# A first full raw-Bass kernel for the macaron block: two routed mixture-of-experts passes around sliding-window attention, hand-synchronised over five engines

A Trainium2 kernel in raw Bass, reviewed for correctness before it was run.

## The reference

~~~python
import numpy as np
import jax
import jax.numpy as jnp
def _softmax(x, axis=-1):
    return jax.nn.softmax(x, axis=axis)
def _gelu(x):
    return jax.nn.gelu(x, approximate=True)
def _silu(x):
    return jax.nn.silu(x)
def _sigmoid(x):
    return jax.nn.sigmoid(x)
def _layernorm(x, axis=-1, eps=1e-05):
    m = jnp.mean(x, axis=axis, keepdims=True)
    v = jnp.var(x, axis=axis, keepdims=True)
    return (x - m) / jnp.sqrt(v + eps)
def _scatter_add(tgt, idx, src, axis=0):
    return tgt.at[idx].add(src)
def _segment_sum(src, seg, n):
    return jax.ops.segment_sum(src, seg, n)
kernel_name = 'mk_macaron_d1_jaxref_r8_150ebf'
def setup_inputs(seed: int=0):
    np.random.seed(seed)
    _w = jnp.asarray
    def _L0_attn_setup():
        import jax, jax.numpy as jnp
        import numpy as np
        B, S, E = (2, 512, 128)
        H = 16
        W = 32
        def _chunk3(x):
            prev = jnp.pad(x[:, :-1], ((0, 0), (1, 0), (0, 0), (0, 0), (0, 0)))
            nxt = jnp.pad(x[:, 1:], ((0, 0), (0, 1), (0, 0), (0, 0), (0, 0)))
            return jnp.stack([prev, x, nxt], axis=-1)
        key = jax.random.key(seed)
        ks = jax.random.split(key, 4)
        hs = jax.random.normal(ks[0], (B, S, E), jnp.float32)
        def lin(k):
            kw, kb = jax.random.split(k)
            return (jax.random.normal(kw, (E, E), jnp.float32) * 0.02, jax.random.normal(kb, (E,), jnp.float32) * 0.02)
        Wq, bq = lin(ks[1])
        Wk, bk = lin(ks[2])
        Wv, bv = lin(ks[3])
        return {'hidden_states': hs, 'Wq': Wq, 'bq': bq, 'Wk': Wk, 'bk': bk, 'Wv': Wv, 'bv': bv}
    _L0_attn_in = _L0_attn_setup()
    def _L0_ffn_setup():
        import jax, jax.numpy as jnp
        import numpy as np
        D_MODEL = 128
        N_EXPERTS = 8
        TOP_K = 2
        HIDDEN = 4 * D_MODEL
        key = jax.random.key(seed)
        ks = jax.random.split(key, 6)
        B, S = (2, 256)
        x = jax.random.normal(ks[0], (B, S, D_MODEL), dtype=jnp.float32)
        shared_w1 = jax.random.normal(ks[1], (HIDDEN, D_MODEL), dtype=jnp.float32) * 0.02
        shared_w2 = jax.random.normal(ks[2], (D_MODEL, HIDDEN), dtype=jnp.float32) * 0.02
        experts_w1 = jax.random.normal(ks[3], (N_EXPERTS, HIDDEN, D_MODEL), dtype=jnp.float32) * 0.02
        experts_w2 = jax.random.normal(ks[4], (N_EXPERTS, D_MODEL, HIDDEN), dtype=jnp.float32) * 0.02
        gate_w = jax.random.normal(ks[5], (N_EXPERTS, D_MODEL), dtype=jnp.float32) * 0.02
        return {'x': x, 'shared_w1': shared_w1, 'shared_w2': shared_w2, 'experts_w1': experts_w1, 'experts_w2': experts_w2, 'gate_w': gate_w}
    _L0_ffn_in = _L0_ffn_setup()
    _d = {'L0_attn_hidden_states': _L0_attn_in['hidden_states'], 'L0_attn_Wq': _L0_attn_in['Wq'], 'L0_attn_bq': _L0_attn_in['bq'], 'L0_attn_Wk': _L0_attn_in['Wk'], 'L0_attn_bk': _L0_attn_in['bk'], 'L0_attn_Wv': _L0_attn_in['Wv'], 'L0_attn_bv': _L0_attn_in['bv'], 'L0_ffn_shared_w1': _L0_ffn_in['shared_w1'], 'L0_ffn_shared_w2': _L0_ffn_in['shared_w2'], 'L0_ffn_experts_w1': _L0_ffn_in['experts_w1'], 'L0_ffn_experts_w2': _L0_ffn_in['experts_w2'], 'L0_ffn_gate_w': _L0_ffn_in['gate_w']}
    _x0 = _d['L0_attn_hidden_states']
    _d['L0_attn_hidden_states'] = jax.random.normal(jax.random.fold_in(jax.random.key(seed), 1), (2, 1024, 128), dtype=_x0.dtype)
    del _x0
    return _d
def reference(L0_attn_hidden_states, L0_attn_Wq, L0_attn_bq, L0_attn_Wk, L0_attn_bk, L0_attn_Wv, L0_attn_bv, L0_ffn_shared_w1, L0_ffn_shared_w2, L0_ffn_experts_w1, L0_ffn_experts_w2, L0_ffn_gate_w):
    def _L0_attn_ref(hidden_states, Wq, bq, Wk, bk, Wv, bv):
        import jax, jax.numpy as jnp
        import numpy as np
        B, S, E = (2, 512, 128)
        H = 16
        W = 32
        def _chunk3(x):
            prev = jnp.pad(x[:, :-1], ((0, 0), (1, 0), (0, 0), (0, 0), (0, 0)))
            nxt = jnp.pad(x[:, 1:], ((0, 0), (0, 1), (0, 0), (0, 0), (0, 0)))
            return jnp.stack([prev, x, nxt], axis=-1)
        b, s, e = hidden_states.shape
        h, w = (H, W)
        d = e // h
        nc = s // w
        q = (hidden_states @ Wq.T + bq) * (1.0 / np.sqrt(d))
        k = hidden_states @ Wk.T + bk
        v = hidden_states @ Wv.T + bv
        q = q.reshape(b, s, h, d)
        k = k.reshape(b, s, h, d)
        v = v.reshape(b, s, h, d)
        cq = q.reshape(b, nc, w, h, d)
        ck3 = _chunk3(k.reshape(b, nc, w, h, d))
        scores = jnp.einsum('bcxhd,bcyhde->bcxhey', cq, ck3).reshape(b, s, h, 3 * w)
        ii = jnp.arange(w)[:, None]
        cc = jnp.arange(w + 1)[None, :]
        beg_mask = cc < w - ii
        end_mask = cc >= w - ii
        neg_inf = jnp.array(-jnp.inf, scores.dtype)
        beg = jnp.where(beg_mask[None, :, None, :], neg_inf, scores[:, :w, :, :w + 1])
        scores = scores.at[:, :w, :, :w + 1].set(beg)
        end = jnp.where(end_mask[None, :, None, :], neg_inf, scores[:, s - w:, :, 3 * w - (w + 1):])
        scores = scores.at[:, s - w:, :, 3 * w - (w + 1):].set(end)
        probs = jax.nn.softmax(scores.astype(jnp.float32), axis=-1).astype(hidden_states.dtype)
        cp = probs.reshape(b, nc, w, h, 3, w)
        cv3 = _chunk3(v.reshape(b, nc, w, h, d))
        attn = jnp.einsum('bcwhpd,bcdhep->bcwhe', cp, cv3).reshape(b, s, h, d)
        return attn.reshape(b, s, e)
    def _L0_ffn_ref(x, shared_w1, shared_w2, experts_w1, experts_w2, gate_w):
        import jax, jax.numpy as jnp
        import numpy as np
        D_MODEL = 128
        N_EXPERTS = 8
        TOP_K = 2
        HIDDEN = 4 * D_MODEL
        B, S, D = x.shape
        T = B * S
        x_flat = x.reshape(T, D)
        shared = jnp.einsum('td,dh->th', x_flat, shared_w1.T)
        shared = jnp.einsum('th,hd->td', jax.nn.silu(shared), shared_w2.T)
        gate_logits = x_flat @ gate_w.T
        top_k_gates, top_k_idx = jax.lax.top_k(gate_logits, TOP_K)
        top_k_gates = jax.nn.softmax(top_k_gates, axis=1)
        gates = jnp.zeros((T, N_EXPERTS), dtype=x.dtype)
        gates = gates.at[jnp.arange(T)[:, None], top_k_idx].set(top_k_gates)
        h = jnp.einsum('td,ehd->teh', x_flat, experts_w1)
        expert_out = jnp.einsum('teh,edh->ted', jax.nn.silu(h), experts_w2)
        selected = jnp.einsum('ted,te->td', expert_out, gates)
        return (shared + selected).reshape(B, S, D)
    x = L0_attn_hidden_states
    x = x + 0.5 * _L0_ffn_ref(_layernorm(x, axis=-1), L0_ffn_shared_w1, L0_ffn_shared_w2, L0_ffn_experts_w1, L0_ffn_experts_w2, L0_ffn_gate_w)
    x = x + _L0_attn_ref(_layernorm(x, axis=-1), L0_attn_Wq, L0_attn_bq, L0_attn_Wk, L0_attn_bk, L0_attn_Wv, L0_attn_bv)
    x = x + 0.5 * _L0_ffn_ref(_layernorm(x, axis=-1), L0_ffn_shared_w1, L0_ffn_shared_w2, L0_ffn_experts_w1, L0_ffn_experts_w2, L0_ffn_gate_w)
    return x
_drawn_inputs = setup_inputs
def setup_inputs(seed=0):
    import zlib
    import numpy as np
    out = dict(_drawn_inputs(seed))
    spreads = {}
    factors = {'L0_attn_Wq': 8.0,
     'L0_attn_bq': 26.34,
     'L0_attn_Wk': 8.0,
     'L0_attn_bk': 64.0,
     'L0_attn_bv': 2.703}
    for name, (base, spread) in spreads.items():
        noise = np.random.default_rng([zlib.crc32(name.encode()), seed]).standard_normal(out[name].shape)
        drawn = base * np.exp(spread * noise) if base else spread * noise
        out[name] = jnp.asarray(drawn.astype(out[name].dtype))
    for name, factor in factors.items():
        out[name] = (out[name] * factor).astype(out[name].dtype)
    return out
~~~

## The kernel

A first version; none has passed the check yet.

The kernel computes half an MoE feed-forward, windowed attention and a second half feed-forward for two batches, all in fp32, with weights and residual stream held in SBUF. Routing computes top-2 experts and a slot for every token. Tokens are scattered into expert-sorted 128-row tiles in DRAM, 31 units (8 shared, 23 expert) run through a software pipeline, and the results are gathered back with their gates. Attention masks K per head group and spreads Q block-diagonally, so one matmul scores four heads for 32 queries, and a ones column in V gives the softmax denominator. The two batches are interleaved by `STAGES`, and every dependency is a counted semaphore.

~~~python
import numpy as np
import concourse.bass as bass
from concourse import mybir
from contextlib import ExitStack
P = 128
B, S, D = 2, 1024, 128
HID, NEXP = 512, 8
SHARED = NEXP
TILES = S // P
KCH = HID // P
SLOT_TILES = (2 * S + NEXP * (P - 1)) // P
UNITS = TILES + SLOT_TILES
HEADS, HD, W = 16, 8, 32
CHUNKS = S // W
CPB = P // W
HG = 4
KEYS = 3 * W
VG = W + 1
EPS = 1e-5
MASKED = -1.0e30
_WIDTHS = [("ident", P), ("tri", P), ("ones", P), ("sel", W), ("rep", P), ("beg", KEYS), ("end", KEYS),
           ("qmask", HG), ("gmask", HG), ("dmask", HG), ("rank", NEXP), ("cum", NEXP * NEXP), ("tile_no", SLOT_TILES),
           ("neg_half", TILES)]
CONST = {}
_at = 0
for _name, _w in _WIDTHS:
    CONST[_name] = (_at, _at + _w)
    _at += _w
NCONST = _at
def shape_constants():
    c = np.zeros((P, NCONST), np.float32)
    p = np.arange(P)
    def put(name, a):
        lo, hi = CONST[name]
        c[:, lo:hi] = np.asarray(a, np.float32).reshape(-1, hi - lo)
    put("ident", np.eye(P))
    put("tri", p[:, None] < p[None, :])
    put("ones", np.ones((P, P)))
    put("sel", (p[:, None] // HG) == np.arange(W)[None, :])
    put("rep", p[:, None] == (p[None, :] // HG))
    row, key = p[:, None] % W, np.arange(KEYS)[None, :]
    put("beg", np.where((key <= W) & (key < W - row), MASKED, 0.0))
    put("end", np.where((key >= 2 * W - 1) & (key - (2 * W - 1) >= W - row), MASKED, 0.0))
    inner = (p[:, None] % W) // HD == np.arange(HG)[None, :]
    put("qmask", inner * np.float32(1.0 / np.sqrt(HD)))
    put("gmask", p[:, None] // W == np.arange(HG)[None, :])
    put("dmask", p[:, None] % HG == np.arange(HG)[None, :])
    put("rank", np.tile(NEXP - np.arange(NEXP), (P, 1)))
    put("cum", np.tile((np.arange(NEXP)[None, :] <= np.arange(NEXP)[:, None]).ravel(), (P, 1)))
    put("tile_no", np.tile(np.arange(SLOT_TILES), (P, 1)))
    put("neg_half", np.full((P, TILES), -0.5))
    return c
def macaron_kernel(nc, x_in, consts, w1t, w2t, gate_wt, wqt, wkt, wvt, bqk, bv_rows, out):
    f32, i32 = mybir.dt.float32, mybir.dt.int32
    ALU, ACT, AX = mybir.AluOpType, mybir.ActivationFunctionType, mybir.AxisListType
    ctx = ExitStack()
    with ctx:
        def sb(name, shape, dt=f32):
            return ctx.enter_context(nc.sbuf_tensor(name, shape, dt))
        def sem(name):
            return ctx.enter_context(nc.semaphore(name))
        rows = [nc.dram_tensor(f"expert_rows{b}", (UNITS * P, D), f32).ap() for b in range(B)]
        yrows = [nc.dram_tensor(f"expert_out{b}", (UNITS * P, D), f32).ap() for b in range(B)]
        vpad = [nc.dram_tensor(f"v_padded{b}", (S + 2 * W, HG * VG), f32).ap() for b in range(B)]
        cst = sb("cst", [P, NCONST])
        def const(name):
            lo, hi = CONST[name]
            return cst[:, lo:hi]
        ident, tri, ones, sel, rep = (const(n) for n in ("ident", "tri", "ones", "sel", "rep"))
        x = sb("x", [P, B, TILES, D])
        xn = sb("xn", [P, B, TILES, D])
        xnt = sb("xnt", [P, B, TILES * P])
        w1 = sb("w1", [P, NEXP + 1, HID])
        w2 = sb("w2", [P, NEXP + 1, KCH, D])
        gw = sb("gw", [P, NEXP])
        wq, wk, wv = sb("wq", [P, D]), sb("wk", [P, D]), sb("wv", [P, D])
        bias = sb("bias", [P, 2])
        bv = sb("bv", [P, D])
        zero = sb("zero", [P, SLOT_TILES * D])
        stats = sb("stats", [P, TILES, 6])
        mv = sb("mv", [P, TILES, 2])
        vare = sb("vare", [P, TILES])
        rstd = sb("rstd", [P, TILES])
        logit = sb("logit", [P, TILES, NEXP])
        top = sb("top", [P, 2, TILES])
        hit = sb("hit", [P, TILES, NEXP])
        best = sb("best", [P, TILES])
        onehot = sb("onehot", [P, 2, TILES, NEXP])
        chosen = sb("chosen", [P, TILES + 1, NEXP])
        gap, egap = sb("gap", [P, TILES]), sb("egap", [P, TILES])
        rden = sb("rden", [P, TILES])
        gate = sb("gate", [P, B, 2, TILES])
        count = sb("count", [P, NEXP], i32)
        ntile = sb("ntile", [P, NEXP])
        ends8 = sb("ends8", [P, NEXP, NEXP])
        end_tile = sb("end_tile", [P, NEXP])
        base = sb("base", [P, NEXP])
        slot = sb("slot", [P, TILES, NEXP])
        slot2 = sb("slot2", [P, 2, TILES, NEXP])
        slotf = sb("slotf", [P, 2, TILES])
        slot_i = sb("slot_i", [P, B, 2, TILES], i32)
        passed = sb("passed", [1, SLOT_TILES, NEXP])
        tile_ef = sb("tile_ef", [1, SLOT_TILES])
        tile_e = sb("tile_e", [1, B, UNITS], i32)
        xrow = sb("xrow", [P, 4, D])
        xt = sb("xt", [P, 2, P])
        th = sb("th", [P, 2, HID])
        act = sb("act", [P, 2, HID])
        act_t = sb("act_t", [P, 2, KCH * P])
        yall = sb("yall", [P, B, UNITS, D])
        got = sb("got", [P, B, 2, TILES, D])
        kt = sb("kt", [P, HG, S + 2 * W])
        bkg = sb("bkg", [P, HG])
        vsb = sb("vsb", [P, TILES, HG, VG])
        vend = sb("vend", [W, HG, VG])
        vwin = sb("vwin", [KEYS, CHUNKS, HG * VG])
        qbd = sb("qbd", [P, 2, P * HG])
        mx = sb("mx", [P, 2, CPB])
        cen = sb("cen", [P, 2, CPB, KEYS])
        prob = sb("prob", [P, 2, CPB, KEYS])
        prob_t = sb("prob_t", [KEYS, 2, CPB * P])
        rsum = sb("rsum", [P, HG * CPB])
        rmask = sb("rmask", [P, HG * CPB, HG])
        omix = sb("omix", [P, HG * CPB, W])
        ps = ctx.enter_context(nc.psum_tensor("ps", [P, 8, 512], f32))
        misc = [6, 7]
        const_in, x_in_sem, w_in, qkv_in, zeroed = (sem(n) for n in ("const_in", "x_arrived", "w_in", "qkv_in", "zeroed"))
        zero_set, preset = sem("zero_set"), sem("preset")
        dve_step = sem("dve_step")
        vare_ready, rstd_ready, xn_ready = sem("vare_ready"), sem("rstd_ready"), sem("xn_ready")
        half_turned, half_copied = sem("half_turned"), sem("half_copied")
        logits_ready, chosen_ready, pos_ready = sem("logits_ready"), sem("chosen_ready"), sem("pos_ready")
        gap_ready, egap_ready, route_ready = sem("gap_ready"), sem("egap_ready"), sem("route_ready")
        xn_stored, scattered = sem("xn_stored"), sem("scattered")
        row_in = [sem(f"row_in{i}") for i in range(4)]
        xt_turned, xt_ready, h_ready, th_ready, act_ready = (sem(n) for n in ("xt_turned", "xt_ready", "h_ready", "th_ready", "act_ready"))
        act_turned, act_t_ready, y_ready, y_copied = (sem(n) for n in ("act_turned", "act_t_ready", "y_ready", "y_copied"))
        y_stored = [sem(f"y_stored{b}") for b in range(B)]
        gathered = [sem(f"gathered{b}") for b in range(B)]
        k_proj, k_ready, v_proj, v_ready, v_stored, vwin_in = (sem(n) for n in ("k_proj", "k_ready", "v_proj", "v_ready", "v_stored", "vwin_in"))
        q_proj, q_ready, s_ready, mx_ready, cen_ready, prob_ready = (sem(n) for n in ("q_proj", "q_ready", "s_ready", "mx_ready", "cen_ready", "prob_ready"))
        prob_turned, prob_t_ready, o_ready, omix_ready, sel_ready, x2_ready = (sem(n) for n in ("prob_turned", "prob_t_ready", "o_ready", "omix_ready", "sel_ready", "x2_ready"))
        rsum_ready, rmask_ready = sem("rsum_ready"), sem("rmask_ready")
        bkg_ready = sem("bkg_ready")
        x_done, stored = sem("x_done"), sem("stored")
        STAGES = [("route", 0, 0), ("route", 0, 1), ("units", 0, 0), ("units", 0, 1),
                  ("attn", 0, 0), ("route", 1, 0), ("attn", 0, 1), ("route", 1, 1),
                  ("units", 1, 0), ("units", 1, 1), ("last", 1, 0), ("last", 1, 1)]
        ln_no = {s: n for n, s in enumerate([s for s in STAGES if s[0] in ("route", "attn")])}
        def fb(f, b):
            return f * B + b
        Y_STORES = (UNITS - 12) // 4 + 1
        block = ctx.enter_context(nc.Block())
        @block.sync
        def _(sp):
            sp.dma_start(x[:, 0], x_in[0].rearrange("(t p) d -> p t d", p=P)).then_inc(x_in_sem, 16)
            sp.dma_start(cst[:, :], consts).then_inc(const_in, 16)
            sp.dma_start(gw[:, :], gate_wt).then_inc(const_in, 16)
            sp.wait_ge(x_in_sem, 16)
            sp.dma_start(x[:, 1], x_in[1].rearrange("(t p) d -> p t d", p=P)).then_inc(x_in_sem, 16)
            sp.dma_start(w1[:, SHARED], w1t[:, SHARED]).then_inc(w_in, 16)
            sp.dma_start(w2[:, SHARED], w2t[:, SHARED]).then_inc(w_in, 16)
            sp.dma_start(w1[:, 0:NEXP], w1t[:, 0:NEXP]).then_inc(w_in, 16)
            sp.dma_start(w2[:, 0:NEXP], w2t[:, 0:NEXP]).then_inc(w_in, 16)
            for dst, src in ((wq, wqt), (wk, wkt), (wv, wvt), (bias, bqk), (bv, bv_rows)):
                sp.dma_start(dst[:, :], src).then_inc(qkv_in, 16)
            def units(f, b):
                g0 = fb(f, b) * UNITS
                sp.wait_ge(xn_stored, 16 * (fb(f, b) + 1))
                def load(u, k):
                    if not isinstance(u, int) or g0 + u >= 4:
                        sp.wait_ge(xt_turned, u + (g0 - 3))
                    sp.dma_start(xrow[:, k], rows[b][bass.ds(u * P, P), :]).then_inc(row_in[k], 16)
                for k in range(4):
                    load(k, k)
                for k in range(4):
                    load(4 + k, k)
                sp.wait_ge(scattered, 16 * 2 * TILES * (fb(f, b) + 1))
                for k in range(4):
                    load(8 + k, k)
                full = (UNITS - 12) // 4
                with sp.Fori(12, 12 + 4 * full - 3, 4) as u:
                    for k in range(4):
                        load(u + k, k)
                    sp.wait_ge(y_copied, u + (g0 + 4 - 4))
                    sp.dma_start(yrows[b][bass.ds((u - 4) * P, 4 * P), :].rearrange("(t p) d -> p t d", p=P),
                                 yall[:, b, bass.ds(u - 4, 4), :]).then_inc(y_stored[b], 16)
                for u in range(12 + 4 * full, UNITS):
                    load(u, u % 4)
                first = 12 + 4 * full - 4
                sp.wait_ge(y_copied, g0 + UNITS)
                sp.dma_start(yrows[b][first * P:, :].rearrange("(t p) d -> p t d", p=P),
                             yall[:, b, first:, :]).then_inc(y_stored[b], 16)
            def xn_store(f, b):
                sp.wait_ge(xn_ready, ln_no[("route", f, b)] + 1)
                if f:
                    sp.wait_ge(xt_turned, (b + 1) * UNITS)
                sp.dma_start(rows[b][0:S, :].rearrange("(t p) d -> p t d", p=P), xn[:, b]).then_inc(xn_stored, 16)
            def attn(b):
                if b == 0:
                    sp.wait_ge(preset, 3)
                    for bb in range(B):
                        for at in (0, S + W):
                            sp.dma_start(vpad[bb][at:at + W, :], vend[:, :, :].rearrange("p g n -> p (g n)")).then_inc(v_stored, 16)
                sp.wait_ge(v_ready, 2 * (b + 1))
                sp.dma_start(vpad[b][W:W + S, :].rearrange("(t p) n -> p t n", p=P),
                             vsb[:, :, :, :].rearrange("p t g n -> p t (g n)")).then_inc(v_stored, 16)
                sp.wait_ge(v_stored, 16 * (5 + b))
                for part in range(3):
                    sp.dma_start(vwin[part * W:(part + 1) * W, :, :],
                                 vpad[b][part * W:part * W + S, :].rearrange("(c p) n -> p c n", p=W)).then_inc(vwin_in, 16)
            def last(b):
                sp.wait_ge(x_done, b + 1)
                sp.dma_start(out[b].rearrange("(t p) d -> p t d", p=P), x[:, b]).then_inc(stored, 16)
            for kind, f, b in STAGES:
                if kind == "units":
                    units(f, b)
                elif kind == "route":
                    xn_store(f, b)
                elif kind == "attn":
                    attn(b)
                else:
                    last(b)
            sp.wait_ge(stored, 16 * B)
        @block.gpsimd
        def _(pool):
            pool.memset(zero[:, :], 0.0).then_inc(zero_set, 1)
            pool.memset(chosen[:, TILES, :], 0.0).then_inc(preset, 1)
            pool.memset(vend[:, :, 0:W], 0.0).then_inc(preset, 1)
            pool.memset(vend[:, :, W:VG], 1.0).then_inc(preset, 1)
            pool.memset(vsb[:, :, :, W:VG], 1.0).then_inc(preset, 1)
            pool.memset(kt[:, :, 0:W], 0.0).then_inc(preset, 1)
            pool.memset(kt[:, :, W + S:], 0.0).then_inc(preset, 1)
            pool.memset(tile_e[:, :, 0:TILES], SHARED).then_inc(preset, 1)
            def norm(n):
                pool.wait_ge(vare_ready, n + 1)
                if n == 0:
                    pool.wait_ge(const_in, 32)
                pool.tensor_tensor(rstd[:, :], vare[:, :], const("neg_half"), ALU.pow).then_inc(rstd_ready, 1)
            def scatter(f, b):
                pool.wait_ge(route_ready, fb(f, b) + 1)
                if fb(f, b) < B:
                    pool.wait_ge(zeroed, 16 * B)
                for t in range(TILES):
                    for k in range(2):
                        pool.indirect_dma_start(
                            out=rows[b], out_offset=bass.IndirectOffsetOnAxis(ap=slot_i[:, b, k, t:t + 1], axis=0),
                            in_=xn[:, b, t, :], in_offset=None).then_inc(scattered, 16)
            def gather(f, b):
                pool.wait_ge(y_stored[b], 16 * Y_STORES * (f + 1))
                for t in range(TILES):
                    for k in range(2):
                        pool.indirect_dma_start(
                            out=got[:, b, k, t, :], out_offset=None, in_=yrows[b],
                            in_offset=bass.IndirectOffsetOnAxis(ap=slot_i[:, b, k, t:t + 1], axis=0)).then_inc(gathered[b], 16)
            for kind, f, b in STAGES:
                if kind == "route":
                    norm(ln_no[(kind, f, b)])
                    scatter(f, b)
                elif kind == "units":
                    gather(f, b)
                elif kind == "attn":
                    norm(ln_no[(kind, f, b)])
        @block.scalar
        def _(s):
            s.wait_ge(zero_set, 1)
            for b in range(B):
                s.dma_start(rows[b][S:, :].rearrange("(t p) d -> p t d", p=P),
                            zero[:, :].rearrange("p (t d) -> p t d", d=D)).then_inc(zeroed, 16)
            def copy_halves(n, b):
                for h in range(2):
                    s.wait_ge(half_turned, 2 * n + h + 1)
                    s.activation(xnt[:, b, h * 512:(h + 1) * 512], ps[:, misc[h], :], ACT.Copy).then_inc(half_copied, 1)
            def route(f, b):
                copy_halves(ln_no[("route", f, b)], b)
                s.wait_ge(gap_ready, fb(f, b) + 1)
                s.activation(egap[:, :], gap[:, :], ACT.Exp).then_inc(egap_ready, 1)
            def units(f, b):
                g0 = fb(f, b) * UNITS
                def tanh(u, k):
                    s.wait_ge(h_ready, u + (g0 + 1))
                    if not isinstance(u, int) or u >= 2:
                        s.wait_ge(act_ready, u + (g0 - 1))
                    elif g0:
                        s.wait_ge(act_ready, g0)
                    s.activation(th[:, k, :], ps[:, k, :], ACT.Tanh, scale=0.5).then_inc(th_ready, 1)
                def copy_act(u, k):
                    s.wait_ge(act_turned, u + (g0 + 1))
                    if not isinstance(u, int) or u >= 2:
                        s.wait_ge(y_ready, u + (g0 - 1))
                    elif g0:
                        s.wait_ge(y_ready, g0)
                    s.activation(act_t[:, k, :], ps[:, 2, :], ACT.Copy, scale=0.5).then_inc(act_t_ready, 1)
                tanh(0, 0)
                for u in range(1, 3):
                    tanh(u, u % 2)
                    copy_act(u - 1, (u - 1) % 2)
                with s.Fori(3, UNITS - 1, 2) as u:
                    for j in range(2):
                        tanh(u + j, (3 + j) % 2)
                        copy_act(u + (j - 1), j % 2)
                copy_act(UNITS - 1, (UNITS - 1) % 2)
            def attn(b):
                n = ln_no[("attn", 0, b)]
                copy_halves(n, b)
                if b == 0:
                    s.wait_ge(preset, 7)
                    s.wait_ge(bkg_ready, 1)
                for h in range(2):
                    s.wait_ge(k_proj, 2 * b + h + 1)
                    for g in range(HG):
                        last = s.activation(kt[:, g, W + h * 512:W + (h + 1) * 512], ps[:, misc[h], :], ACT.Identity,
                                            bias=bkg[:, g:g + 1], scale=const("gmask")[:, g:g + 1])
                    last.then_inc(k_ready, 1)
                v0 = b * TILES * HG
                def exp(v, k):
                    s.wait_ge(cen_ready, v + (v0 + 1))
                    if not isinstance(v, int) or v0 + v >= 2:
                        s.wait_ge(prob_turned, v + (v0 - 1))
                    s.activation(prob[:, k], cen[:, k], ACT.Exp).then_inc(prob_ready, 1)
                def copy_prob(v, k):
                    s.wait_ge(prob_turned, v + (v0 + 1))
                    if not isinstance(v, int) or v0 + v >= 2:
                        s.wait_ge(o_ready, v + (v0 - 1))
                    s.activation(prob_t[:, k, :], ps[0:KEYS, 2 + k, :], ACT.Copy).then_inc(prob_t_ready, 1)
                exp(0, 0)
                exp(1, 1)
                copy_prob(0, 0)
                with s.Fori(2, TILES * HG - 1, 2) as v:
                    for j in range(2):
                        exp(v + j, j)
                        copy_prob(v + (j - 1), 1 - j)
                copy_prob(TILES * HG - 1, 1)
            for kind, f, b in STAGES:
                if kind == "route":
                    route(f, b)
                elif kind == "units":
                    units(f, b)
                elif kind == "attn":
                    attn(b)
        @block.tensor
        def _(pe):
            pe.wait_ge(const_in, 32)
            def turn_halves(n, b):
                pe.wait_ge(xn_ready, n + 1)
                for h in range(2):
                    for t in range(4):
                        last = pe.transpose(ps[:, misc[h], t * P:(t + 1) * P], xn[:, b, 4 * h + t, :], ident)
                    last.then_inc(half_turned, 1)
            def route(f, b):
                n, r = ln_no[("route", f, b)], fb(f, b)
                turn_halves(n, b)
                pe.wait_ge(half_copied, 2 * n + 2)
                for t in range(TILES):
                    last = pe.matmul(ps[:, misc[0], t * NEXP:(t + 1) * NEXP], xnt[:, b, t * P:(t + 1) * P], gw[:, :],
                                     start=True, stop=True)
                last.then_inc(logits_ready, 1)
                pe.wait_ge(chosen_ready, r + 1)
                for t in range(TILES):
                    pe.matmul(ps[:, misc[1], (t + 1) * NEXP:(TILES + 1) * NEXP].rearrange("p (t e) -> p t e", e=NEXP),
                              ones, chosen[:, t:t + 1, :].to_broadcast([P, TILES - t, NEXP]),
                              start=(t == 0), stop=False, skip_group_check=True)
                last = pe.matmul(ps[:, misc[1], 0:(TILES + 1) * NEXP], tri, chosen[:, :, :].rearrange("p t e -> p (t e)"),
                                 start=False, stop=True, skip_group_check=True)
                last.then_inc(pos_ready, 1)
            def units(f, b):
                r = fb(f, b)
                g0 = r * UNITS
                pe.wait_ge(route_ready, r + 1)
                if r == 0:
                    pe.wait_ge(w_in, 16 * 4)
                if f == 1 and b == 0:
                    pe.wait_ge(x2_ready, B * TILES)
                if g0:
                    pe.wait_ge(act_ready, g0)
                    pe.wait_ge(act_t_ready, g0)
                    pe.wait_ge(y_copied, g0)
                arrived = [r * len(range(k, UNITS, 4)) for k in range(4)]
                def turn_rows(u, k):
                    if isinstance(u, int):
                        pe.wait_ge(row_in[k], 16 * (arrived[k] + u // 4 + 1))
                    else:
                        pe.wait_ge(row_in[k], (u + (4 * (arrived[k] + 1) - k)) * 4)
                    pe.wait_ge(xt_ready, u + g0)
                    pe.transpose(ps[:, 4, 0:P], xrow[:, k, :], ident).then_inc(xt_turned, 1)
                def up(u, k):
                    e = pe.value_load(tile_e[0:1, b, bass.ds(u, 1)], min_val=0, max_val=NEXP)
                    pe.wait_ge(xt_ready, u + (g0 + 1))
                    if not isinstance(u, int) or u >= 2:
                        pe.wait_ge(act_ready, u + (g0 - 1))
                    pe.matmul(ps[:, k, :], xt[:, k, :], w1[:, bass.ds(e, 1), :].rearrange("p a n -> p (a n)"),
                              start=True, stop=True).then_inc(h_ready, 1)
                def turn_act(u, k):
                    pe.wait_ge(act_ready, u + (g0 + 1))
                    pe.wait_ge(act_t_ready, u + g0)
                    for c in range(KCH):
                        last = pe.transpose(ps[:, 2, c * P:(c + 1) * P], act[:, k, c * P:(c + 1) * P], ident)
                    last.then_inc(act_turned, 1)
                def down(u, k):
                    e = pe.value_load(tile_e[0:1, b, bass.ds(u, 1)], min_val=0, max_val=NEXP)
                    pe.wait_ge(act_t_ready, u + (g0 + 1))
                    pe.wait_ge(y_copied, u + g0)
                    for c in range(KCH):
                        last = pe.matmul(ps[:, 3, 0:D], act_t[:, k, c * P:(c + 1) * P],
                                         w2[:, bass.ds(e, 1), c, :].rearrange("p a n -> p (a n)"),
                                         start=(c == 0), stop=(c == KCH - 1))
                    last.then_inc(y_ready, 1)
                turn_rows(0, 0)
                for u in range(3):
                    turn_rows(u + 1, (u + 1) % 4)
                    up(u, u % 2)
                    if u >= 1:
                        turn_act(u - 1, (u - 1) % 2)
                    if u >= 2:
                        down(u - 2, (u - 2) % 2)
                loops = (UNITS - 4) // 4
                with pe.Fori(3, 4 * loops, 4) as u:
                    for j in range(4):
                        turn_rows(u + (j + 1), j)
                        up(u + j, (3 + j) % 2)
                        turn_act(u + (j - 1), (2 + j) % 2)
                        down(u + (j - 2), (1 + j) % 2)
                for u in range(3 + 4 * loops, UNITS):
                    if u + 1 < UNITS:
                        turn_rows(u + 1, (u + 1) % 4)
                    up(u, u % 2)
                    turn_act(u - 1, (u - 1) % 2)
                    down(u - 2, (u - 2) % 2)
                u = UNITS
                turn_act(u - 1, (u - 1) % 2)
                down(u - 2, (u - 2) % 2)
                down(u - 1, (u - 1) % 2)
            def attn(b):
                n = ln_no[("attn", 0, b)]
                turn_halves(n, b)
                pe.wait_ge(half_copied, 2 * n + 2)
                if b == 0:
                    pe.wait_ge(qkv_in, 16 * 5)
                for h in range(2):
                    pe.matmul(ps[:, misc[h], :], wk[:, :], xnt[:, b, h * 512:(h + 1) * 512],
                              start=True, stop=True).then_inc(k_proj, 1)
                for h in range(2):
                    pe.wait_ge(k_ready, 2 * b + h + 1)
                    for t in range(4):
                        last = pe.matmul(ps[:, misc[h], t * P:(t + 1) * P], xnt[:, b, (4 * h + t) * P:(4 * h + t + 1) * P],
                                         wv[:, :], start=True, stop=True)
                    last.then_inc(v_proj, 1)
                blk0, v0 = b * TILES, b * TILES * HG
                pe.wait_ge(v_ready, 2 * (b + 1))
                pe.wait_ge(vwin_in, 16 * 3 * (b + 1))
                pe.wait_ge(act_ready, B * UNITS)
                pe.wait_ge(act_t_ready, B * UNITS)
                pe.wait_ge(y_copied, B * UNITS)
                def q_block(blk):
                    pe.wait_ge(q_ready, blk + blk0)
                    pe.matmul(ps[:, 6, 0:P], wq[:, :], xnt[:, b, bass.ds(blk * P, P)], start=True, stop=True)\
                      .then_inc(q_proj, 1)
                def scores(blk, g, ring, edge):
                    v = blk * HG + g
                    if g == 0:
                        pe.wait_ge(q_ready, blk + (blk0 + 1))
                    if not isinstance(v, int) or v0 + v >= 2:
                        pe.wait_ge(cen_ready, v + (v0 - 1))
                    for c in range(CPB):
                        mask = "beg" if edge == 0 and c == 0 else "end" if edge == 1 and c == CPB - 1 else None
                        dst = ps[:, g % 2, c * KEYS:(c + 1) * KEYS]
                        last = pe.matmul(dst, qbd[:, ring, c * P:(c + 1) * P],
                                         kt[:, g, bass.ds(blk * P + c * W, KEYS)], start=True, stop=(mask is None))
                        if mask:
                            last = pe.matmul(dst, rep, const(mask), start=False, stop=True)
                    last.then_inc(s_ready, 1)
                def turn_prob(v, k):
                    pe.wait_ge(prob_ready, v + (v0 + 1))
                    if not isinstance(v, int) or v0 + v >= 2:
                        pe.wait_ge(prob_t_ready, v + (v0 - 1))
                    for c in range(CPB):
                        last = pe.transpose(ps[0:KEYS, 2 + k, c * P:(c + 1) * P], prob[:, k, c, :], ident)
                    last.then_inc(prob_turned, 1)
                def mix(blk, g):
                    v = blk * HG + g
                    pe.wait_ge(prob_t_ready, v + (v0 + 1))
                    if g == 0 and (not isinstance(blk, int) or blk0 + blk >= 1):
                        pe.wait_ge(omix_ready, (blk + blk0) * 2)
                    for c in range(CPB):
                        at = (g % 2) * CPB * VG + c * VG
                        last = pe.matmul(ps[:, 4 + g // 2, at:at + VG], prob_t[:, g % 2, c * P:(c + 1) * P],
                                         vwin[:, bass.ds(blk * CPB + c, 1), g * VG:(g + 1) * VG].rearrange("p a n -> p (a n)"),
                                         start=True, stop=True)
                    last.then_inc(o_ready, 1)
                def pick(blk):
                    pe.wait_ge(omix_ready, (blk + blk0) * 2 + 2)
                    if not isinstance(blk, int) or blk0 + blk >= 1:
                        pe.wait_ge(x2_ready, blk + blk0)
                    for c in range(CPB):
                        last = pe.matmul(ps[c * W:(c + 1) * W, 7, 0:D], sel,
                                         omix[:, :, :].rearrange("p (g c) n -> p g c n", c=CPB)[:, :, c, :],
                                         start=True, stop=True)
                    last.then_inc(sel_ready, 1)
                def unit(blk, g, ring, edge):
                    v = blk * HG + g
                    scores(blk, g, ring, edge)
                    if g == 1:
                        nxt = blk + 1
                        if not isinstance(blk, int) or blk + 1 < TILES:
                            q_block(nxt)
                    if not isinstance(v, int) or v >= 1:
                        turn_prob(v - 1, (g - 1) % 2)
                    if not isinstance(v, int) or v >= 2:
                        mix(blk if g >= 2 else blk - 1, (g - 2) % HG)
                    if g == 2 and (not isinstance(blk, int) or blk >= 1):
                        pick(blk - 1)
                q_block(0)
                for g in range(HG):
                    unit(0, g, 0, 0)
                with pe.Fori(1, TILES - 2, 2) as blk:
                    for j in range(2):
                        for g in range(HG):
                            unit(blk + j, g, (1 + j) % 2, None)
                end = TILES - 1
                for g in range(HG):
                    unit(end, g, end % 2, 1)
                turn_prob(TILES * HG - 1, 1)
                mix(end, 2)
                mix(end, 3)
                pick(end)
            for kind, f, b in STAGES:
                if kind == "route":
                    route(f, b)
                elif kind == "units":
                    units(f, b)
                elif kind == "attn":
                    attn(b)
        @block.vector
        def _(v):
            steps = [0]
            def step(ins):
                steps[0] += 1
                ins.then_inc(dve_step, 1)
                v.wait_ge(dve_step, steps[0])
            def norm(n, b):
                for t in range(TILES):
                    last = v.bn_stats(stats[:, t, :], x[:, b, t, :])
                step(last)
                for t in range(TILES):
                    last = v.bn_aggr(mv[:, t, :], stats[:, t, :])
                step(last)
                v.tensor_scalar(vare[:, :], mv[:, :, 1], EPS, None, ALU.add).then_inc(vare_ready, 1)
                v.wait_ge(rstd_ready, n + 1)
                for t in range(TILES):
                    last = v.tensor_scalar(xn[:, b, t, :], x[:, b, t, :], mv[:, t, 0:1], rstd[:, t:t + 1],
                                           ALU.subtract, ALU.mult)
                last.then_inc(xn_ready, 1)
            def over_experts(a):
                return a.unsqueeze(2).to_broadcast([P, TILES, NEXP])
            def route(f, b):
                n, r = ln_no[("route", f, b)], fb(f, b)
                if f == 0:
                    v.wait_ge(x_in_sem, 16 * (b + 1))
                norm(n, b)
                v.wait_ge(logits_ready, r + 1)
                if r == 0:
                    v.wait_ge(const_in, 32)
                    v.wait_ge(preset, 7)
                step(v.tensor_copy(logit[:, :, :], ps[:, misc[0], 0:TILES * NEXP].rearrange("p (t e) -> p t e", e=NEXP)))
                rank = const("rank").unsqueeze(1).to_broadcast([P, TILES, NEXP])
                for k in range(2):
                    step(v.tensor_reduce(top[:, k, :], logit[:, :, :], AX.X, ALU.max))
                    step(v.tensor_tensor(hit[:, :, :], logit[:, :, :], over_experts(top[:, k, :]), ALU.is_equal))
                    step(v.tensor_tensor(hit[:, :, :], hit[:, :, :], rank, ALU.mult))
                    step(v.tensor_reduce(best[:, :], hit[:, :, :], AX.X, ALU.max))
                    step(v.tensor_tensor(onehot[:, k], rank, over_experts(best[:, :]), ALU.is_equal))
                    if k == 0:
                        step(v.scalar_tensor_tensor(logit[:, :, :], onehot[:, 0], -3.0e38, logit[:, :, :], ALU.mult, ALU.add))
                v.tensor_tensor(chosen[:, 0:TILES, :], onehot[:, 0], onehot[:, 1], ALU.add).then_inc(chosen_ready, 1)
                v.tensor_tensor(gap[:, :], top[:, 1, :], top[:, 0, :], ALU.subtract).then_inc(gap_ready, 1)
                v.wait_ge(egap_ready, r + 1)
                step(v.tensor_scalar(rden[:, :], egap[:, :], 1.0, None, ALU.add))
                step(v.reciprocal(rden[:, :], rden[:, :]))
                step(v.tensor_scalar(gate[:, b, 0, :], rden[:, :], 0.5, None, ALU.mult))
                step(v.tensor_tensor(gate[:, b, 1, :], gate[:, b, 0, :], egap[:, :], ALU.mult))
                v.wait_ge(pos_ready, r + 1)
                pos = ps[:, misc[1], 0:TILES * NEXP].rearrange("p (t e) -> p t e", e=NEXP)
                cnt = ps[:, misc[1], TILES * NEXP:(TILES + 1) * NEXP]
                step(v.tensor_scalar(count[:, :], cnt, float(P - 1), None, ALU.add))
                step(v.tensor_scalar(count[:, :], count[:, :], 7, None, ALU.logical_shift_right))
                step(v.tensor_copy(ntile[:, :], count[:, :]))
                step(v.tensor_tensor(ends8[:, :, :], ntile[:, :].unsqueeze(1).to_broadcast([P, NEXP, NEXP]),
                                     const("cum").rearrange("p (a c) -> p a c", c=NEXP), ALU.mult))
                step(v.tensor_reduce(end_tile[:, :], ends8[:, :, :], AX.X, ALU.add))
                step(v.tensor_tensor(passed[:, :, :], end_tile[0:1, :].unsqueeze(1).to_broadcast([1, SLOT_TILES, NEXP]),
                                     const("tile_no")[0:1, :].unsqueeze(2).to_broadcast([1, SLOT_TILES, NEXP]), ALU.is_le))
                step(v.tensor_reduce(tile_ef[:, :], passed[:, :, :], AX.X, ALU.add))
                step(v.tensor_scalar(tile_e[:, b, TILES:UNITS], tile_ef[:, :], float(NEXP - 1), None, ALU.min))
                step(v.tensor_tensor(base[:, :], end_tile[:, :], ntile[:, :], ALU.subtract))
                step(v.tensor_scalar(base[:, :], base[:, :], float(P), float(S), ALU.mult, ALU.add))
                step(v.tensor_tensor(slot[:, :, :], pos, base[:, :].unsqueeze(1).to_broadcast([P, TILES, NEXP]), ALU.add))
                for k in range(2):
                    step(v.tensor_tensor(slot2[:, k], slot[:, :, :], onehot[:, k], ALU.mult))
                step(v.tensor_reduce(slotf[:, :, :], slot2[:, :, :, :], AX.X, ALU.add))
                v.tensor_copy(slot_i[:, b, :, :], slotf[:, :, :]).then_inc(route_ready, 1)
            def units(f, b):
                g0 = fb(f, b) * UNITS
                def copy_xt(u, k):
                    v.wait_ge(xt_turned, u + (g0 + 1))
                    if not isinstance(u, int) or u >= 2:
                        v.wait_ge(h_ready, u + (g0 - 1))
                    elif g0:
                        v.wait_ge(h_ready, g0)
                    v.tensor_copy(xt[:, k, :], ps[:, 4, 0:P]).then_inc(xt_ready, 1)
                def silu(u, k):
                    v.wait_ge(th_ready, u + (g0 + 1))
                    if not isinstance(u, int) or u >= 2:
                        v.wait_ge(act_turned, u + (g0 - 1))
                    elif g0:
                        v.wait_ge(act_turned, g0)
                    v.scalar_tensor_tensor(act[:, k, :], th[:, k, :], 1.0, ps[:, k, :], ALU.add, ALU.mult)\
                     .then_inc(act_ready, 1)
                def copy_y(u):
                    v.wait_ge(y_ready, u + (g0 + 1))
                    v.tensor_copy(yall[:, b, bass.ds(u, 1), :].rearrange("p a n -> p (a n)"), ps[:, 3, 0:D])\
                     .then_inc(y_copied, 1)
                if f:
                    v.wait_ge(y_stored[b], 16 * Y_STORES)
                copy_xt(0, 0)
                for u in range(3):
                    copy_xt(u + 1, (u + 1) % 2)
                    silu(u, u % 2)
                    if u >= 2:
                        copy_y(u - 2)
                with v.Fori(3, UNITS - 3, 2) as u:
                    for j in range(2):
                        copy_xt(u + (j + 1), j % 2)
                        silu(u + j, (3 + j) % 2)
                        copy_y(u + (j - 2))
                copy_xt(UNITS - 1, (UNITS - 1) % 2)
                for u in range(UNITS - 2, UNITS):
                    silu(u, u % 2)
                    copy_y(u - 2)
                copy_y(UNITS - 2)
                copy_y(UNITS - 1)
            def combine(f, b):
                step(v.scalar_tensor_tensor(x[:, b].rearrange("p t d -> p (t d)"), yall[:, b, 0:TILES, :].rearrange("p t d -> p (t d)"),
                                            0.5, x[:, b].rearrange("p t d -> p (t d)"), ALU.mult, ALU.add))
                v.wait_ge(gathered[b], 16 * 2 * TILES * (f + 1))
                for k in range(2):
                    for t in range(TILES):
                        last = v.scalar_tensor_tensor(x[:, b, t, :], got[:, b, k, t, :], gate[:, b, k, t:t + 1], x[:, b, t, :],
                                                      ALU.mult, ALU.add)
                    if k == 0:
                        step(last)
                return last
            def attn(b):
                n = ln_no[("attn", 0, b)]
                step(combine(0, b))
                norm(n, b)
                if b == 0:
                    v.wait_ge(qkv_in, 16 * 5)
                    v.tensor_scalar(bkg[:, :], const("gmask"), bias[:, 1:2], None, ALU.mult).then_inc(bkg_ready, 1)
                else:
                    v.wait_ge(v_stored, 16 * 5)
                for h in range(2):
                    v.wait_ge(v_proj, 2 * b + h + 1)
                    for g in range(HG):
                        last = v.tensor_tensor(vsb[:, 4 * h:4 * h + 4, g, 0:W],
                                               ps[:, misc[h], :].rearrange("p (t g n) -> p t g n", g=HG, n=W)[:, :, g, :],
                                               bv[:, g * W:(g + 1) * W].unsqueeze(1).to_broadcast([P, 4, W]), ALU.add)
                    last.then_inc(v_ready, 1)
                blk0, v0 = b * TILES, b * TILES * HG
                qmask = const("qmask").unsqueeze(1).to_broadcast([P, P, HG])
                def spread_q(blk, ring):
                    v.wait_ge(q_proj, blk + (blk0 + 1))
                    if not isinstance(blk, int) or blk0 + blk >= 2:
                        v.wait_ge(s_ready, (blk + (blk0 - 1)) * HG)
                    v.scalar_tensor_tensor(qbd[:, ring, :].rearrange("p (q h) -> p q h", h=HG),
                                           ps[:, 6, 0:P].unsqueeze(2).to_broadcast([P, P, HG]), bias[:, 0:1],
                                           qmask, ALU.add, ALU.mult).then_inc(q_ready, 1)
                def centre(i, k):
                    sc = ps[:, k, 0:CPB * KEYS].rearrange("p (c n) -> p c n", n=KEYS)
                    v.wait_ge(s_ready, i + (v0 + 1))
                    v.tensor_reduce(mx[:, k, :], sc, AX.X, ALU.max).then_inc(mx_ready, 1)
                    v.wait_ge(mx_ready, i + (v0 + 1))
                    if not isinstance(i, int) or v0 + i >= 2:
                        v.wait_ge(prob_ready, i + (v0 - 1))
                    v.tensor_tensor(cen[:, k], sc, mx[:, k, :].unsqueeze(2).to_broadcast([P, CPB, KEYS]), ALU.subtract)\
                     .then_inc(cen_ready, 1)
                def weigh(blk):
                    v.wait_ge(o_ready, (blk + blk0) * HG + HG)
                    half = HG // 2 * CPB
                    for z in range(2):
                        o = ps[:, 4 + z, 0:half * VG].rearrange("p (a n) -> p a n", n=VG)
                        last = v.reciprocal(rsum[:, z * half:(z + 1) * half], o[:, :, W])
                    last.then_inc(rsum_ready, 1)
                    v.wait_ge(rsum_ready, blk + (blk0 + 1))
                    v.tensor_tensor(rmask[:, :, :], rsum[:, :].unsqueeze(2).to_broadcast([P, HG * CPB, HG]),
                                    const("dmask").unsqueeze(1).to_broadcast([P, HG * CPB, HG]), ALU.mult).then_inc(rmask_ready, 1)
                    v.wait_ge(rmask_ready, blk + (blk0 + 1))
                    if not isinstance(blk, int) or blk0 + blk >= 1:
                        v.wait_ge(sel_ready, blk + blk0)
                    for z in range(2):
                        o = ps[:, 4 + z, 0:half * VG].rearrange("p (a n) -> p a n", n=VG)[:, :, 0:W]
                        v.tensor_tensor(omix[:, z * half:(z + 1) * half, :].rearrange("p a (h d) -> p a h d", d=HD),
                                        o.rearrange("p a (h d) -> p a h d", d=HD),
                                        rmask[:, z * half:(z + 1) * half, :].unsqueeze(3).to_broadcast([P, half, HG, HD]),
                                        ALU.mult).then_inc(omix_ready, 1)
                def residual(blk):
                    v.wait_ge(sel_ready, blk + (blk0 + 1))
                    xb = x[:, b, bass.ds(blk, 1), :].rearrange("p a n -> p (a n)")
                    v.tensor_tensor(xb, ps[:, 7, 0:D], xb, ALU.add).then_inc(x2_ready, 1)
                def unit(blk, g, ring):
                    later = not isinstance(blk, int) or blk >= 1
                    centre(blk * HG + g, g % 2)
                    if g == 1 and (not isinstance(blk, int) or blk + 1 < TILES):
                        spread_q(blk + 1, 1 - ring)
                    if g == 2 and later:
                        weigh(blk - 1)
                    if g == 3 and later:
                        residual(blk - 1)
                spread_q(0, 0)
                for g in range(HG):
                    unit(0, g, 0)
                with v.Fori(1, TILES - 2, 2) as blk:
                    for j in range(2):
                        for g in range(HG):
                            unit(blk + j, g, (1 + j) % 2)
                for g in range(HG):
                    unit(TILES - 1, g, (TILES - 1) % 2)
                weigh(TILES - 1)
                residual(TILES - 1)
                v.wait_ge(x2_ready, blk0 + TILES)
            for kind, f, b in STAGES:
                if kind == "route":
                    route(f, b)
                elif kind == "units":
                    units(f, b)
                elif kind == "attn":
                    attn(b)
                else:
                    combine(f, b).then_inc(x_done, 1)
def kernel(**inputs):
    import concourse.bacc as bacc
    from concourse.bass_utils import run_bass_kernel_spmd
    a = {k[3:]: np.asarray(v) for k, v in inputs.items()}
    up = np.concatenate([a["ffn_experts_w1"], a["ffn_shared_w1"][None]])
    down = np.concatenate([a["ffn_experts_w2"], a["ffn_shared_w2"][None]])
    arrays = {
        "x_in": a["attn_hidden_states"],
        "consts": shape_constants(),
        "w1t": up.transpose(2, 0, 1),
        "w2t": down.reshape(NEXP + 1, D, KCH, P).transpose(3, 0, 2, 1),
        "gate_wt": a["ffn_gate_w"].T,
        "wqt": a["attn_Wq"].T,
        "wkt": a["attn_Wk"].T,
        "wvt": a["attn_Wv"].T,
        "bqk": np.stack([a["attn_bq"], a["attn_bk"]], axis=1),
        "bv_rows": np.broadcast_to(a["attn_bv"], (P, D)),
    }
    arrays = {k: np.ascontiguousarray(v) for k, v in arrays.items()}
    nc = bacc.Bacc("TRN2", target_bir_lowering=False, num_devices=1)
    args = [nc.dram_tensor(k, v.shape, mybir.dt.from_np(v.dtype), kind="ExternalInput").ap() for k, v in arrays.items()]
    out = nc.dram_tensor("out", (B, S, D), mybir.dt.float32, kind="ExternalOutput").ap()
    macaron_kernel(nc, *args, out)
    r = run_bass_kernel_spmd(nc, [arrays], core_ids=[0])
    return r.results[0]["out"]
~~~

## The check

The check is the build for the chip, then a run in the instruction-level simulator with its race detector on. The run must end, and the outputs must be finite and agree with the reference within bounds. The ways it can end:

A. it passes
B. a data race: two accesses to the same memory (SBUF, PSUM or DRAM) that nothing orders, a PSUM bank conflict among them
C. a semaphore race: a wait that different increments can meet, or an increment or clear that is not ordered with a wait and can change what the wait sees
D. deadlock or hang: instructions wait on each other for ever, whether the build finds the cycle, the simulator stops, or the run times out
E. NaN or inf turns up in an output or on the way
F. wrong values: finite, but they differ from the reference by more than the check allows
G. a read of memory that was never written or still holds another tile's data, or an access out of bounds
H. the build refuses the kernel: no space, an operand or instruction that the hardware rules do not allow, or a check of the builder such as low-precision accumulation
I. the chip stops the program with an error

## The review, before the run

**Space.** SBUF tensors come to about 202,400 bytes per partition, under the roughly 208 KiB usable on trn2. `ps` fills the eight PSUM banks. About 60 semaphores are used.

**Loop trips.**
- SP's `Fori(12, 25, 4)` makes 4 trips and leaves units 28–30.
- PE's `Fori(3, 24, 4)` makes 6, DVE's `Fori(3, 28, 2)` 13, and ACT's `Fori(3, 30, 2)` 14.
- The attention loops cover blocks 1–6 and units 2–31.
- Each bound gives the same trips whether the end is inclusive or exclusive.
- `Y_STORES` is 5, matching four loop stores plus one tail.

**Row ring.** `arrived` counts 8, 8, 8, 7 loads per slot, and the loop form `(u + (4*(arrived[k]+1) - k))*4` agrees with the integer form. At the batch boundary, `xt_turned >= 28` alone would not protect slot 0, last used by unit 28. SP's earlier `sp.wait_ge(y_copied, g0 + UNITS)` closes that gap.

**PSUM in the unit pipeline.**
- Banks 0/1 are guarded by `act_ready`, bank 2 by `act_t_ready`, bank 3 by `y_copied`, bank 4 by `xt_ready`.
- ACT's tanh and DVE's silu on one bank are ordered by `th_ready`.

**PSUM in attention.**
- Score banks wait on `cen_ready`, transposes on `prob_t_ready`, mix banks on `omix_ready`, bank 6 on `q_ready`, bank 7 on `x2_ready`.
- Stage changes wait on `xn_ready` or the full unit counts.
- Tracing the first two blocks and the tail on PE, ACT and DVE shows no cycle.

**Position matmul.** Columns 0–7 of bank 7 get only the `tri` matmul with `start=False`. The first `ones` matmul clears the written bits of the whole bank (Trainium skill, "PSUM — Partial Sum Buffer"), so `tri` overwrites there and accumulates elsewhere.

**Same-engine reads after writes.** DVE uses `step`, or `mx_ready`, `rsum_ready`, `rmask_ready`. `yall` read in `combine` is ordered through `y_ready`, since PE's `down` waited on `y_copied`. The ones column of `vsb` is covered because DVE waited for `preset` 7 before `v_ready`.

**Layouts and numerics.** Window offsets, masks through `rep`, the `dmask`/`sel` reduction, padding with V=0 and weight 1, silu by tanh, gates carrying 0.5, and slot arithmetic match the reference. At most 23 expert tiles are needed. Padding rows are zeroed, then stale but finite, and never gathered. `-1e30` replaces `-inf`, so no NaN arises.

**DMA semaphores.**
- `const_in`, `w_in`, `qkv_in` and `zeroed` are waited for only at their totals.
- `v_stored` and `vwin_in` are waited for only at a running total of everything issued so far.
- `x_in_sem` and `row_in` are serialised. `y_stored` and `gathered` are split per batch.
- `xn_stored` and `scattered` are shared by both batches but waited for per batch.

**Least trusted: `xn_stored` and `scattered`.** SP's stage order is `xn_store(0,0)`, `xn_store(0,1)`, then `units(0,0)`. The second store waits only for `xn_ready >= 2`. DVE reaches that without anything having waited for the first store. Both can be in flight when SP runs `sp.wait_ge(xn_stored, 16 * (fb(f, b) + 1))` with value 16. Increments of either store can meet that wait, and the loads then read `rows[0]`.

`scattered` repeats this. Batch 0 issues 16 indirect DMAs and batch 1 issues 16 more after `route_ready >= 2`, with no wait for the first set. SP's wait for 256 can be met by a mix of both batches. The pattern returns at f=1: the wait for 768 on `scattered` can have the scatters of (1,0) and (1,1) outstanding.

The Trainium skill ("DMA: Bandwidth & Descriptors") says completion is not FIFO per issuing engine and asks for one semaphore per transfer in flight. A detector that treats a queue as FIFO would let it through.

**Second doubt.** `indirect_dma_start(out=rows[b], ...)` names the whole tensor, while SP stores and loads rows 0–1023 unordered with the scatters. Actual addresses start at row 1024, so only a coarse detector objects.

**Smaller doubts.** `ALU.pow` on GpSimd, the integer shift immediate, and near-tie routing.

Chances: A 31%, B 13%, C 37%, D 3%, E 2%, F 6%, G 2%, H 5%, I 1%.

Forecast: C.

## The result

The version failed with a semaphore race.

~~~text
SemaphoreRace: SP (I-71) waits for semaphore $119 xn_stored >= 16, which can be met by SP (I-67) (incremented it to 16) and also by SP (I-69) (incremented it to 32): on hardware the wait may pass after either.
~~~

## The repair

A later version passed the same check. Against the failing version:

~~~diff
--- before.py
+++ after.py
@@ -131,7 +131,7 @@
         half_turned, half_copied = sem("half_turned"), sem("half_copied")
         logits_ready, chosen_ready, pos_ready = sem("logits_ready"), sem("chosen_ready"), sem("pos_ready")
         gap_ready, egap_ready, route_ready = sem("gap_ready"), sem("egap_ready"), sem("route_ready")
-        xn_stored, scattered = sem("xn_stored"), sem("scattered")
+        xn_stored, scattered = ([sem(f"{n}{b}") for b in range(B)] for n in ("xn_stored", "scattered"))
         row_in = [sem(f"row_in{i}") for i in range(4)]
         xt_turned, xt_ready, h_ready, th_ready, act_ready = (sem(n) for n in ("xt_turned", "xt_ready", "h_ready", "th_ready", "act_ready"))
         act_turned, act_t_ready, y_ready, y_copied = (sem(n) for n in ("act_turned", "act_t_ready", "y_ready", "y_copied"))
@@ -166,7 +166,7 @@
                 sp.dma_start(dst[:, :], src).then_inc(qkv_in, 16)
             def units(f, b):
                 g0 = fb(f, b) * UNITS
-                sp.wait_ge(xn_stored, 16 * (fb(f, b) + 1))
+                sp.wait_ge(xn_stored[b], 16 * (f + 1))
                 def load(u, k):
                     if not isinstance(u, int) or g0 + u >= 4:
                         sp.wait_ge(xt_turned, u + (g0 - 3))
@@ -175,7 +175,7 @@
                     load(k, k)
                 for k in range(4):
                     load(4 + k, k)
-                sp.wait_ge(scattered, 16 * 2 * TILES * (fb(f, b) + 1))
+                sp.wait_ge(scattered[b], 16 * 2 * TILES * (f + 1))
                 for k in range(4):
                     load(8 + k, k)
                 full = (UNITS - 12) // 4
@@ -195,7 +195,7 @@
                 sp.wait_ge(xn_ready, ln_no[("route", f, b)] + 1)
                 if f:
                     sp.wait_ge(xt_turned, (b + 1) * UNITS)
-                sp.dma_start(rows[b][0:S, :].rearrange("(t p) d -> p t d", p=P), xn[:, b]).then_inc(xn_stored, 16)
+                sp.dma_start(rows[b][0:S, :].rearrange("(t p) d -> p t d", p=P), xn[:, b]).then_inc(xn_stored[b], 16)
             def attn(b):
                 if b == 0:
                     sp.wait_ge(preset, 3)
@@ -245,7 +245,7 @@
                     for k in range(2):
                         pool.indirect_dma_start(
                             out=rows[b], out_offset=bass.IndirectOffsetOnAxis(ap=slot_i[:, b, k, t:t + 1], axis=0),
-                            in_=xn[:, b, t, :], in_offset=None).then_inc(scattered, 16)
+                            in_=xn[:, b, t, :], in_offset=None).then_inc(scattered[b], 16)
             def gather(f, b):
                 pool.wait_ge(y_stored[b], 16 * Y_STORES * (f + 1))
                 for t in range(TILES):
~~~

## Why

**The fault.** One semaphore counts the stores of both batches. `xn_store` ends in `.then_inc(xn_stored, 16)` whatever `b` is, and `units` waits with `sp.wait_ge(xn_stored, 16 * (fb(f, b) + 1))`. That wait takes the first 16 counts to belong to batch 0.

**Order of events.** `STAGES` begins `("route", 0, 0), ("route", 0, 1), ("units", 0, 0)`. In code order SP therefore does three things:

- It waits for `xn_ready >= 1` and starts the store into `rows[0]`.
- It waits for `xn_ready >= 2` and starts the store into `rows[1]`.
- It enters `units(0, 0)` and waits for `xn_stored >= 16`.

Nothing between the two starts waits for the first store. The second `xn_ready` comes from DVE's `norm` for batch 1, and that path has no wait on `xn_stored`. Pool's step on that path waits for `vare_ready`, after `scatter(0, 0)` has waited for `route_ready` and `zeroed`. None of these is a completion of the store.

Both stores may therefore be outstanding at the wait, with 32 counts due and 16 asked for. This is the tool's message: the wait for 16 can be met by I-67 or by I-69, which took the count to 16 and to 32. The value 16 occurs only for `fb(f, b) == 0`, so the wait I-71 is the one in `units(0, 0)`. Both stores are issued by SP, and the checker did not accept that as an order between their completions.

**The same pattern elsewhere, by reading.**

- At f=1, Pool issues the scatters of (1,0) and (1,1) with no wait for the first set, and SP's wait on `scattered` in `units(1, 0)` is for 768 of a possible 1,024.
- `scattered` has it at f=0 too. Pool issues 16 indirect DMAs for batch 0 and 16 for batch 1, and SP's first wait is for 256 of a possible 512.

The message names only `xn_stored`. Whether the tool would have reported `scattered` next is not run.

**The repair.** The diff makes both semaphores lists, one per batch. The wait becomes `sp.wait_ge(xn_stored[b], 16 * (f + 1))`, and the store increments `xn_stored[b]`. At f=0 only one store can raise `xn_stored[0]`, and the wait asks for all of it. At f=1 the wait asks for 32, and SP itself waited for the first 16 in `units(0, b)` before it issued the second store. The target is always everything issued so far on that semaphore.

The `scattered[b]` lines work alike. Each set of 16 scatters adds 256, and SP waits for the running total on that semaphore, 256 and then 512. Pool starts the set for f=1 only after `gather(0, b)`, which waits for `y_stored[b]`. SP raises `y_stored[b]` only after its own wait on `scattered[b]`.

This cures the fault, since the count now identifies the data. The reported fault is answered by the declaration and the two `xn_stored` lines. The `scattered` lines close the sibling. Nothing else in the diff differs, so the rest of the kernel passed unchanged.

**Not settled.** No run shows a load that read a stale row. No run repaired `xn_stored` alone.

## On a chip

It could do harm. The Trainium skill's page "DMA: Bandwidth & Descriptors" says that with two DMAs in flight on one semaphore, early engine completions of the second can fill the count before the first has landed, and that stale data was seen this way on trn2; here loads could then read rows of `rows[0]` that the store has not reached. By the code DVE does a whole routing pass between the two stores, so a failure may be rare, and no chip run is shown.

## The review in hindsight

The review named the cause and chose the right letter. The deciding step was to lay out SP's stage order, "`xn_store(0,0)`, `xn_store(0,1)`, then `units(0,0)`", and then to ask whether anything had waited for the first store before the second began. It found that "DVE reaches that without anything having waited for the first store", which is the situation in the tool's message. It also carried the argument to f=1 and to `scattered`, both of which the repair covers.

One ground the review gave for a possible pass was that "A detector that treats a queue as FIFO would let it through". The two stores are both SP DMAs and the tool still objected, so that exemption did not exist here. The other doubts, among them the whole-tensor scatter against rows 0–1023 and `ALU.pow` on GpSimd, were not faults for this check: the repaired version keeps those lines and passed.

## What to carry to other kernels

When stages of two batches are interleaved, list for each DMA semaphore every transfer that can be in flight when a wait on it runs. If the wait asks for less than the total issued by then, and nothing held the start of the later transfers until the earlier ones were complete, different transfers can meet it, even when one engine issues them all. Give each batch or slot its own semaphore, or wait for the earlier transfer before starting the next. Where several DMAs share a semaphore, or a batch uses its own again, check that each wait asks for every transfer that can have been started by then, or that the later ones start after a wait for the earlier.
